# A change to a kernel

A Trainium2 kernel in raw Bass. Each change is traced through the code before it is run; then its result is given, and at the end why.

## The inputs

From the reference program:

~~~python
kernel_name = 'mk_vit_tower_d2_tok_img768_r4_fab26f'
~~~

The reference program's inputs, by name, type and shape:

~~~text
x: float32 [64, 3, 128, 128]
L0_tok_W: float32 [192, 768]
L0_tok_b: float32 [192]
L0_attn_w_qkv: float32 [192, 576]
L0_attn_w_o: float32 [192, 192]
L0_ffn_W_qkv: float32 [576, 192]
L0_ffn_b_qkv: float32 [576]
L0_ffn_W_gate: float32 [8, 192]
L0_ffn_b_gate: float32 [8]
L0_ffn_A: float32 [8, 16, 192]
L0_ffn_B_lora: float32 [8, 576, 16]
L0_ffn_W_proj: float32 [192, 192]
L0_ffn_b_proj: float32 [192]
L1_attn_qkv_w: float32 [576, 192]
L1_attn_out_w: float32 [192, 192]
L1_attn_anchor_q: float32 [1, 12, 192]
L1_attn_w_local: float32 []
L1_attn_w_stride: float32 []
L1_attn_w_global: float32 []
L1_ffn_Wg: float32 [3, 192]
L1_ffn_W1: float32 [3, 192, 768]
L1_ffn_b1: float32 [3, 768]
L1_ffn_W2: float32 [3, 768, 192]
L1_ffn_b2: float32 [3, 192]
~~~

## The kernel

This version passes the check below. Parts that the changes do not touch are left out, as marked.

~~~python
from contextlib import ExitStack
from collections import namedtuple
import numpy as np
import concourse.bass as bass
from concourse import mybir
F32 = mybir.dt.float32
F32R = mybir.dt.float32r
BF16 = mybir.dt.bfloat16
ALU = mybir.AluOpType
ACT = mybir.ActivationFunctionType
AX = mybir.AxisListType
BATCH, CHANNELS, IMAGE, PATCH = 64, 3, 128, 16
SEQ = (IMAGE // PATCH) ** 2
TOKENS = BATCH * SEQ
D, HEADS = 192, 12
HD = D // HEADS
D_IN = PATCH * PATCH * CHANNELS
KIN = D_IN // 128
TILE = 128
GROUP = 4
GT = GROUP * TILE
STEPS = TOKENS // GT
HALF = D // 2
VAUG = HD + 1
LORA_EXPERTS, RANK, LORA_SCALE = 8, 16, 2.0
GATE = LORA_EXPERTS + LORA_EXPERTS * RANK
TERMS = ((0, 0), (1, 1), (0, 2), (1, 3), (2, 0), (3, 1))
WINDOW, STRIDE, ANCHORS = 12, 3, 12
HG = 4
NHG = HEADS // HG
AROWS = HG * ANCHORS
EXPERTS, FF = 3, 768
MF = FF // 128
LN_EPS, NORM_MIN = 1e-5, 1e-6
CHOICE = 11
MASKED = -1e30
BANK = 512
C_ID = 0
C_BAND = C_ID + 128
C_COS = C_BAND + 128
C_SIN = C_COS + 4 * 2 * HEADS
C_STRIDE = C_SIN + 4 * 2 * HEADS
C_PAD = C_STRIDE + 1
C_HEAD = C_PAD + 1
C_TRI = C_HEAD + HG
C_HALFNEG = C_TRI + 64
C_MEAN = C_HALFNEG + 1
C_END = C_MEAN + 128
def build(nc, a):
    ctx = ExitStack()
    with ctx:
        def sb(name, shape, dt=F32):
            return ctx.enter_context(nc.sbuf_tensor(name, shape, dt))
        def sem(name):
            return ctx.enter_context(nc.semaphore(name))
        def sems(prefix, names):
            return namedtuple(prefix.rstrip("_"), names)(*(sem(prefix + n) for n in names.split()))
# ... lines 58 to 62 left out
        qkv_w = [sb(f"qkv_w{i}", [HALF + 1, 4, 3 * D], F32R) for i in range(3)]
        out_w = [sb(f"out_w{i}", [128, 2, D]) for i in range(3)]
        gate_w = sb("gate_w", [HALF + 1, 4, GATE], F32R)
        qkv_b = sb("qkv_b", [128, 3 * D])
        lora_up = sb("lora_up", [128, 3 * D])
# ... lines 68 to 75 left out
        ident = cst[:, C_ID:C_ID + 128]
# ... lines 77 to 81 left out
        head_rows = cst[:, C_HEAD:C_HEAD + HG]
# ... lines 83 to 95 left out
        qk = sb("qk", [128, GROUP, 2 * HEADS, 32])
# ... lines 97 to 127 left out
        down = spare[:, GROUP * GATE:GROUP * (GATE + 128)].rearrange("p (t n) -> p t n", t=GROUP)
        down_t = spare[:, GROUP * (GATE + 128):].rearrange("p (t n) -> p t n", t=GROUP)
        o_glob = spare[:, 0:GROUP * D].rearrange("p (t n) -> p t n", t=GROUP)
        o_str = spare[:, GROUP * D:2 * GROUP * D].rearrange("p (t n) -> p t n", t=GROUP)
        v_tok = o = ln
        BLOCKS = 2 * HEADS * SEQ
        q_t = arena[:, 0:2 * NHG * TILE].rearrange("p (s g n) -> p s g n", s=2, g=NHG)
        k_blk = arena[:, 768:768 + 2 * BLOCKS].rearrange("p (s b g n) -> p s b g n", s=2, b=2, g=NHG)
# ... lines 136 to 143 left out
        QK_AT = 2 * EXPERTS * FF
# ... lines 145 to 147 left out
        GATE_AT = QK_AT + 18 * D
        gate_raw = arena[0:HALF + 1, GATE_AT:GATE_AT + 2 * GATE].rearrange("p (c n) -> p c n", c=2)
        TOP_AT = GATE_AT + 2 * GATE
        top_raw = arena[0:HALF + 1, TOP_AT:TOP_AT + 8].rearrange("p (c n) -> p c n", c=2)
        ANC_AT = TOP_AT + 8
        anc_km = arena[:, ANC_AT:ANC_AT + NHG * AROWS].rearrange("p (g n) -> p g n", g=NHG)
        BM_AT = ANC_AT + NHG * AROWS
        anc_bm = arena[0:AROWS, BM_AT:BM_AT + NHG * 128].rearrange("p (g n) -> p g n", g=NHG)
        anc_ke = spare[:, 0:NHG * AROWS].rearrange("p (g n) -> p g n", g=NHG)
        anc_be = spare[0:AROWS, 144:144 + NHG * 128].rearrange("p (g n) -> p g n", g=NHG)
        rot_a = spare[0:HALF, 528:720].rearrange("p (u s f) -> p u s f", s=2, f=4)
        rot_b = spare[0:HALF, 720:912].rearrange("p (u s f) -> p u s f", s=2, f=4)
        split_w = ((qkv_raw[1], qkv_w[1]), (gate_raw, gate_w), (qkv_raw[2], qkv_w[2]), (qkv_raw[0], qkv_w[0]),
                   (w1_raw, w1), (top_raw, top_w))
        ps = [ctx.enter_context(nc.psum_tensor(f"ps{i}", [128, 4 * BANK], F32)) for i in range(2)]
        def slot(n, cols):
            return ps[n // 2][:, n % 2 * 2 * BANK:n % 2 * 2 * BANK + cols]
        def la_out(t):
            at = ((0, 3), (1, 3)) if t % 2 == 0 else ((t // 2, 0), (t // 2, 1))
            return [ps[s][:, k * BANK:(k + 1) * BANK] for s, k in at]
        x_loaded, tok_w_loaded, weights_loaded, mlp_w_loaded, stored = (
            sem(n) for n in "x_loaded tok_w_loaded weights_loaded mlp_w_loaded stored".split())
        setup = sem("setup")
        setup_anchor_exp, setup_anchor_relu = sem("setup_anchor_exp"), sem("setup_anchor_relu")
        rotated = sem("rotated")
        setup_dve, setup_band_exp = sem("setup_dve"), sem("setup_band_exp")
        tok_mm, embedded = sem("tok_mm"), sem("embedded")
        LN = [sems(f"ln{i}_", "stats aggr eps rstd shift high full split turned copied") for i in range(4)]
        AT = [sems(f"at{i}_", "qkv copied laid turned q_copied k_laid scores max shifted exp sums inv normed "
                              "probs_turned probs_copied av") for i in range(2)]
        w_high, w_low = sem("w_high"), sem("w_low")
        OUT = [sems(f"out{i}_", "turned copied mm added") for i in range(3)]
        RT = sems("route_", "mm copied chain shifted exp down turned turned_copied")
        LA = sems("la_", "qkv relu copied strided heads turned turned_copied blocks local local_masked kv kvb "
                         "kvc anchors anchor_n anchor_i ao globals gbd out qsum n_loc n_max "
                         "n_inv n_w loc glob str sum1 sum2")
        ML = sems("ml_", "gate gathered mean logits chain shifted exp biased acc0 acc1 up gelu outputs down")
        block = ctx.enter_context(nc.Block())
        N_W = 17
        @block.sync
        def _(sp):
# ... lines 189 to 192 left out
            for dst, src in ([(qkv_raw[i], f"qkv_w{i}") for i in range(3)] + [(gate_raw, "gate_w")]
                             + [(out_w[i][:, :, :], f"out_w{i}") for i in range(3)]
                             + [(causal[:, :], "causal"), (identb[:, :], "identb"), (lora_up[:, :], "lora_up"),
                                (anc_k[:, :, :], "anc_k"), (anc_b[:, :, :], "anc_b"), (band_w[:, :], "band_w"),
                                (anc_km, "anc_km"), (anc_bm, "anc_bm"), (qkv_b[:, :], "qkv_b")]):
                sp.dma_start(dst, a[src]).then_inc(weights_loaded, 16)
            for dst, src in ((w1_raw, "w1"), (w2[:, :, :, :], "w2"), (top_raw, "top_w"), (b2[:, :, :], "b2")):
                sp.dma_start(dst, a[src]).then_inc(mlp_w_loaded, 16)
            def step(i, last):
                for s in AT:
                    sp.wait_ge(s.copied, i * GROUP + GROUP)
                    for b in range(2):
                        for e in range(2):
                            sp.dma_start(vals[64 * e:64 * e + 64, :, b, e, :],
                                         v_tok[64 * b:64 * b + 64, :, e * HALF:(e + 1) * HALF]).then_inc(s.laid, 16)
                if not last:
                    sp.wait_ge(LA.out, i * GROUP + GROUP)
                    sp.dma_start(x_t, a["x"][bass.ds(i + 1, 1)].rearrange("o p k n -> (o p) k n")).then_inc(x_loaded, 16)
                for t in range(GROUP):
                    sp.wait_ge(ML.down, i * GROUP + (t + 2))
                    sp.dma_start(a["out"][bass.ds(i * GROUP + t, 1)].rearrange("o p n -> (o p) n"),
                                 h[:, t, :]).then_inc(stored, 16)
# ... lines 215 to 219 left out
        def _(pe):
            def bank(t, k, n=BANK):
                return ps[t % 2][:, k * BANK:k * BANK + n]
            def tok(t):
                return slice(t * TILE, (t + 1) * TILE)
            def products(dst, act_cols, w, w_cols, bias_row, stop=True):
                for n, (x_c, w_c) in enumerate(TERMS):
                    rows = slice(0, HALF + (1 if bias_row and x_c == 1 else 0))
                    mm = pe.matmul(dst, ln_t[rows, x_c, act_cols], w[rows, w_c, w_cols], start=(n == 0),
                                   stop=stop and n == len(TERMS) - 1)
                return mm
            def turn_heads(dst, t):
                for c in range(6):
                    mm = pe.transpose(dst[:, c // NHG * BANK + c % NHG * TILE:][:, 0:TILE],
                                      qk[:, t, 4 * c:4 * c + 4, :].rearrange("p a b -> p (a b)"), ident)
                return mm
            def attention(s, o_s, out_wt, causal_mask, bias_row):
                def turn(t):
                    pe.wait_ge(s.copied, done[t])
                    if t >= 2:
                        pe.wait_ge(s.q_copied, done[t - 2])
                        pe.wait_ge(s.k_laid, done[t - 2])
                    else:
                        pe.wait_ge(s.copied, done[2])
                    turn_heads(slot(t % 2, 2 * BANK), t).then_inc(s.turned, 1)
                def scores(t):
                    dst = slot(2 + t % 2, HEADS * SEQ)
                    pe.wait_ge(s.q_copied, done[t])
                    pe.wait_ge(s.k_laid, done[t])
                    pe.wait_ge(*(s.shifted, done[t - 2]) if t >= 2 else (s.copied, done[3]))
                    if causal_mask:
                        for n in (0, BANK):
                            cols = slice(n, min(n + BANK, HEADS * SEQ))
                            pe.matmul(dst[:, cols], identb[:, :], causal[:, 0:cols.stop - n], start=True, stop=False,
                                      skip_group_check=True)
                    for g in range(NHG):
                        for b in range(2):
                            mm = pe.matmul(dst[64 * b:64 * b + 64, g * HG * SEQ:(g + 1) * HG * SEQ],
                                           q_t[:, t % 2, g, b * SEQ:(b + 1) * SEQ], k_blk[:, t % 2, b, g, :],
                                           start=not causal_mask, stop=True, skip_group_check=True)
                    mm.then_inc(s.scores, 1)
                def turn_probs(t):
                    dst = slot(t % 2, 6 * TILE)
                    pe.wait_ge(s.normed, done[t])
                    pe.wait_ge(*(s.probs_copied, done[t - 2]) if t >= 2 else (s.k_laid, done[t + 2]))
                    for c in range(6):
                        mm = pe.transpose(dst[:, c * TILE:(c + 1) * TILE], prob[:, t, c * TILE:(c + 1) * TILE], ident)
                    mm.then_inc(s.probs_turned, 1)
                def weigh_values(t):
                    dst = slot(2 + t % 2, 2 * TILE)
                    pe.wait_ge(s.probs_copied, done[t])
                    pe.wait_ge(*(o_s.copied, done[t - 2]) if t >= 2 else (s.shifted, done[t + 2]))
                    if t == 0:
                        pe.wait_ge(s.laid, laid)
# ... lines 274 to 298 left out
            def project(o_s, out_wt, bias_row):
                for t in range(GROUP):
                    pe.wait_ge(o_s.copied, done[t])
                    if t >= 2:
                        pe.wait_ge(o_s.added, done[t - 2])
                    rows = slice(0, 65 if bias_row else 64)
                    pe.matmul(bank(t, 1, D), o_t[:, 0, tok(t)], out_wt[:, 0, :], start=True, stop=False)
                    pe.matmul(bank(t, 1, D), o_t[rows, 1, tok(t)], out_wt[rows, 1, :],
                              start=False, stop=True).then_inc(o_s.mm, 1)
            def norm_stage(s):
                for t in range(GROUP):
                    pe.wait_ge(s.split, done[t])
                    if t >= 2:
                        pe.wait_ge(s.copied, done[t - 2])
                    for c in range(4):
                        mm = pe.transpose(bank(t, 0)[0:HALF, c * TILE:(c + 1) * TILE],
                                          ln_s[:, t, c // 2, c % 2 * HALF:(c % 2 + 1) * HALF], ident)
                    mm.then_inc(s.turned, 1)
            def qkv_stage(s, norm, w, lora):
                for t in range(GROUP):
                    pe.wait_ge(*((RT.turned_copied if lora else norm.copied), done[t]))
                    pe.wait_ge(*(s.copied, done[t - 2]) if t >= 2
                               else ((RT.turned_copied if lora else norm.copied), done[t + 2]))
                    for k, cols in enumerate((slice(0, 2 * D), slice(2 * D, 3 * D))):
                        dst = bank(t, k, cols.stop - cols.start)
                        mm = products(dst, tok(t), w, cols, False, stop=not lora)
                        if lora:
                            mm = pe.matmul(dst, down_t[:, t, :], lora_up[:, cols], start=False, stop=True)
                    mm.then_inc(s.qkv, 1)
            pe.wait_ge(tok_w_loaded, 32)
            with pe.Fori(0, STEPS) as i:
                base = pe.snap(i * GROUP + 1)
                done = [pe.snap(i * GROUP + t + 1) for t in range(GROUP)]
                laid = pe.snap(i * 64 + 64)
                pe.wait_ge(x_loaded, pe.snap(i * 16 + 16))
                for t in range(GROUP):
                    pe.wait_ge(*(embedded, done[t - 2]) if t >= 2 else (ML.down, base))
                    for k in range(KIN):
                        mm = pe.matmul(bank(t, 1, D), x_t[:, k, tok(t)], tok_w[:, k, :],
                                       start=(k == 0), stop=(k == KIN - 1))
                    mm.then_inc(tok_mm, 1)
                pe.wait_ge(weights_loaded, 16 * N_W)
                pe.wait_ge(mlp_w_loaded, 16 * 4)
                pe.wait_ge(setup, 6)
                pe.wait_ge(w_low, len(split_w))
                pe.wait_ge(setup_dve, 11)
                norm_stage(LN[0])
                qkv_stage(AT[0], LN[0], qkv_w[0], False)
                attention(AT[0], OUT[0], out_w[0], True, False)
                norm_stage(LN[1])
                for t in range(GROUP):
                    pe.wait_ge(LN[1].copied, done[t])
                    pe.wait_ge(*(RT.copied, done[t - 2]) if t >= 2 else (LN[1].copied, done[t + 2]))
                    products(bank(t, 0, GATE), tok(t), gate_w, slice(0, GATE), True).then_inc(RT.mm, 1)
                for t in range(GROUP):
                    pe.wait_ge(RT.down, done[t])
                    pe.wait_ge(*(RT.turned_copied, done[t - 2]) if t >= 2 else (RT.copied, done[t + 2]))
                    pe.transpose(bank(t, 0, TILE), down[:, t, :], ident).then_inc(RT.turned, 1)
                qkv_stage(AT[1], LN[1], qkv_w[1], True)
                attention(AT[1], OUT[1], out_w[1], False, True)
                norm_stage(LN[2])
                w = qkv_w[2]
                for t in range(GROUP):
                    pe.wait_ge(LN[2].copied, done[t])
                    pe.wait_ge(*(LA.copied, done[t - 2]) if t >= 2 else (LN[2].copied, done[t + 2]))
                    products(bank(t, 0, 2 * D), tok(t), w, slice(0, 2 * D), False)
                    products(bank(t, 1, D), tok(t), w, slice(2 * D, 3 * D), False).then_inc(LA.qkv, 1)
                for t in range(GROUP):
                    pe.wait_ge(LA.heads, done[t])
                    pe.wait_ge(*(LA.turned_copied, done[t - 2]) if t >= 2 else (LA.copied, done[t + 2]))
                    turn_heads(ps[t % 2], t).then_inc(LA.turned, 1)
                for t in range(GROUP):
                    pe.wait_ge(LA.strided, done[t])
# ... lines 372 to 381 left out
                def local(t):
                    pe.wait_ge(LA.turned_copied, done[t])
                    pe.wait_ge(LA.blocks, done[t])
                    if t >= 2:
                        pe.wait_ge(LA.local_masked, done[t - 2])
                    else:
                        pe.wait_ge(LA.turned_copied, done[t + 2])
                        pe.wait_ge(LA.kvb, done[t + 2])
                    for g in range(NHG):
                        mm = pe.matmul(bank(t, g), qk_t[:, t, NHG + g, :], q_blk[:, t % 2, g, :], start=True, stop=True)
                    mm.then_inc(LA.local, 1)
                def anchors(t):
                    pe.wait_ge(LA.kvc, done[t])
                    pe.wait_ge(*(LA.ao, done[t - 2]) if t >= 2 else (LA.kvb, done[t + 2]))
                    for g in range(NHG):
                        mm = pe.matmul(bank(t, 3)[0:AROWS, g * 34:(g + 1) * 34], anc_k[:, g, :],
                                       kvc[:, t, g, :, :].rearrange("p b v -> p (b v)"),
                                       start=True, stop=True, skip_group_check=True)
                    mm.then_inc(LA.anchors, 1)
                def global_states(t):
                    pe.wait_ge(LA.ao, done[t])
                    pe.wait_ge(*(LA.gbd, done[t - 2]) if t >= 2 else (LA.ao, done[t + 2]))
                    for g in range(NHG):
                        mm = pe.matmul(bank(t, 3)[:, g * 34:(g + 1) * 34], anc_b[:, g, :],
                                       ao[:, t, 2 * g:2 * g + 2, :].rearrange("p b v -> p (b v)"),
                                       start=True, stop=True, skip_group_check=True)
                    mm.then_inc(LA.globals, 1)
                def three_bands(t):
                    loc, lin = la_out(t)
                    pe.wait_ge(LA.gbd, done[3 if t == 0 else t])
                    pe.wait_ge(LA.local_masked, done[(0, 2, 2, 3)[t]])
                    if t == 2:
# ... lines 414 to 438 left out
                for t in range(GROUP):
# ... lines 440 to 442 left out
                    pe.transpose(bank(t, 2)[:, 0:TILE], o[:, t, 0:128], ident)
                    pe.transpose(bank(t, 2)[0:64, TILE:2 * TILE], o[:, t, 128:D], ident).then_inc(OUT[2].turned, 1)
                project(OUT[2], out_w[2], False)
                norm_stage(LN[3])
                for t in range(GROUP):
                    pe.wait_ge(LN[3].copied, done[t])
                    if t >= 2:
                        pe.wait_ge(ML.gathered, done[t - 2])
                    products(bank(t, 2, 4), tok(t), top_w, slice(0, 4), False).then_inc(ML.gate, 1)
                units = pe.snap(i * (EXPERTS * MF))
                for u in range(EXPERTS * MF):
                    if u >= 2:
                        pe.wait_ge(ML.gelu, units + (u - 1))
                    if u == 2:
                        pe.wait_ge(ML.gathered, done[3])
                        pe.matmul(bank(0, 2, GROUP * 4), image_mean, tok_lg[:, :, :].rearrange("p t n -> p (t n)"),
                                  start=True, stop=True).then_inc(ML.mean, GROUP)
                    for n, (x_c, w_c) in enumerate(TERMS):
                        rows = slice(0, HALF + (x_c == 1))
# ... lines 462 to 465 left out
                for t in range(GROUP):
                    if t >= 2:
                        pe.wait_ge(ML.down, pe.snap(i * GROUP + t))
                    for e in range(EXPERTS):
                        for m in range(MF):
# ... lines 471 to 474 left out
        def _(act):
            def bank(t, k, n=BANK):
                return ps[t % 2][:, k * BANK:k * BANK + n]
            def tok(t):
                return slice(t * TILE, (t + 1) * TILE)
            def copy_norm(s):
                for t in range(GROUP):
                    act.wait_ge(s.turned, done[t])
                    act.activation(ln_t[0:HALF, :, tok(t)], bank(t, 0)[0:HALF, :].rearrange("p (c n) -> p c n", c=4),
                                   ACT.Copy).then_inc(s.copied, 1)
            def copy_out(t, src, ready, copied):
                act.wait_ge(ready, done[t])
                act.activation(o_t[:, 0, tok(t)], src[:, 0:TILE], ACT.Copy)
                act.activation(o_t[0:64, 1, tok(t)], src[0:64, TILE:2 * TILE], ACT.Copy).then_inc(copied, 1)
            def split_high(s):
                for t in range(GROUP):
                    act.wait_ge(s.shift, done[t])
                    act.activation(ln_s[:, t, 0, :].bitcast(F32R), h[:, t, :], ACT.Identity,
                                   bias=neg_mr[:, t:t + 1], scale=rstd[:, t:t + 1]).then_inc(s.high, 1)
            def attention(s, o_s):
                def copy_q(t):
                    act.wait_ge(s.turned, done[t])
                    if t >= 2:
                        act.wait_ge(s.scores, done[t - 2])
                    act.activation(q_t[:, t % 2, :, :].rearrange("p g n -> p (g n)"), slot(t % 2, NHG * TILE),
                                   ACT.Copy).then_inc(s.q_copied, 1)
                def exponentials(t):
                    act.wait_ge(s.shifted, done[t])
                    act.activation(prob[:, t, :], prob[:, t, :], ACT.Exp, scale=HD ** -0.5).then_inc(s.exp, 1)
                def copy_probs(t):
                    act.wait_ge(s.probs_turned, done[t])
                    if t >= 2:
                        act.wait_ge(s.av, done[t - 2])
                    act.activation(prob_t[:, t % 2, :, :].rearrange("p c n -> p (c n)"), slot(t % 2, 6 * TILE),
                                   ACT.Copy).then_inc(s.probs_copied, 1)
                def copy_output(t):
                    copy_out(t, slot(2 + t % 2, 2 * TILE), s.av, o_s.copied)
                copy_q(0)
                copy_q(1)
                copy_q(2)
                exponentials(0)
                copy_q(3)
                exponentials(1)
                copy_probs(0)
                exponentials(2)
                copy_probs(1)
                exponentials(3)
                copy_output(0)
                copy_probs(2)
                copy_output(1)
                copy_probs(3)
                copy_output(2)
                copy_output(3)
# ... lines 528 to 532 left out
            for raw, w in split_w:
                if raw is qkv_raw[0]:
                    act.wait_ge(rotated, 4)
                if raw is w1_raw:
                    act.wait_ge(mlp_w_loaded, 16 * 4)
                act.activation(w[:, 0:2, :], raw, ACT.Copy).then_inc(w_high, 1)
            act.wait_ge(w_low, len(split_w))
            act.wait_ge(setup, 6)
            with act.Fori(0, STEPS) as i:
# ... lines 542 to 544 left out
                for t in range(GROUP):
                    act.wait_ge(AT[0].qkv, done[t])
                    act.activation(qk[:, t, :, 0:HD], bank(t, 0, 2 * D).rearrange("p (u f) -> p u f", f=HD), ACT.Copy)
                    act.activation(v_tok[:, t, :], bank(t, 1, D), ACT.Copy).then_inc(AT[0].copied, 1)
                attention(AT[0], OUT[0])
                split_high(LN[1])
                copy_norm(LN[1])
                for t in range(GROUP):
                    act.wait_ge(RT.mm, done[t])
                    act.activation(gates[:, t, :], bank(t, 0, GATE), ACT.Copy).then_inc(RT.copied, 1)
                act.wait_ge(RT.shifted, done[GROUP - 1])
                act.activation(lgt[:, :, :], lgt[:, :, :], ACT.Exp).then_inc(RT.exp, GROUP)
                for t in range(GROUP):
                    act.wait_ge(RT.turned, done[t])
                    act.activation(down_t[:, t, :], bank(t, 0, TILE), ACT.Copy).then_inc(RT.turned_copied, 1)
                attention(AT[1], OUT[1])
                split_high(LN[2])
                copy_norm(LN[2])
                for t in range(GROUP):
                    act.wait_ge(LA.qkv, done[t])
                    act.activation(fe[:, t, :], bank(t, 0, 2 * D), ACT.Exp)
                    act.activation(fr[:, t, :], bank(t, 0, 2 * D), ACT.Relu).then_inc(LA.relu, 1)
                    act.activation(vcat[:, t, 0, :, 0:HD], bank(t, 1, D).rearrange("p (u f) -> p u f", f=HD),
                                   ACT.Copy).then_inc(LA.copied, 1)
                for t in range(GROUP):
                    act.wait_ge(LA.turned, done[t])
                    act.activation(qk_t[:, t, :, :].rearrange("p (s g) n -> p s (g n)", s=2),
                                   ps[t % 2][:, 0:2 * BANK].rearrange("p (s n) -> p s n", s=2)[:, :, 0:NHG * TILE],
                                   ACT.Copy).then_inc(LA.turned_copied, 1)
                for t in range(GROUP):
                    copy_out(t, bank(t, 2), OUT[2].turned, OUT[2].copied)
                split_high(LN[3])
                copy_norm(LN[3])
                for t in range(GROUP):
                    act.wait_ge(ML.gate, done[t])
                    act.activation(tok_lg[:, t, :], bank(t, 2, 4), ACT.Copy).then_inc(ML.gathered, 1)
                units = act.snap(i * (EXPERTS * MF))
                for u in range(EXPERTS * MF):
                    act.wait_ge(ML.up, units + (u + 1))
                    act.activation(hid[:, u, :], bank(u, 0), ACT.Gelu).then_inc(ML.gelu, 1)
                    if u == 1:
                        act.wait_ge(ML.mean, done[3])
                        act.activation(tlg[:, :, :].rearrange("p t n -> p (t n)"), bank(0, 2, GROUP * 4),
                                       ACT.Copy).then_inc(ML.logits, GROUP)
                    if u == 4:
                        act.wait_ge(ML.shifted, done[3])
                        act.activation(lgt[:, :, 0:EXPERTS], lgt[:, :, 0:EXPERTS], ACT.Exp).then_inc(ML.exp, GROUP)
        @block.gpsimd
        def _(pool):
# ... lines 594 to 601 left out
            def root(s):
                for p in range(0, GROUP, 2):
                    pool.wait_ge(s.eps, done[p + 1])
                    pool.tensor_tensor(rstd[:, p:p + 2], var_eps[:, p:p + 2], half_neg.to_broadcast([128, 2]),
                                       ALU.pow).then_inc(s.rstd, 2)
            def divide(s):
                for t in range(GROUP):
                    weights = prob[:, t, :].rearrange("p (h k) -> p h k", h=HEADS)
                    pool.wait_ge(s.inv, done[t])
                    pool.tensor_tensor(weights, weights, row_inv[:, t, :].unsqueeze(2)
                                       .to_broadcast([128, HEADS, SEQ]), ALU.mult).then_inc(s.normed, 1)
            with pool.Fori(0, STEPS) as i:
                done = [pool.snap(i * GROUP + t + 1) for t in range(GROUP)]
# ... lines 615 to 636 left out
        def _(dve):
            def bank(t, k, n=BANK):
                return ps[t % 2][:, k * BANK:k * BANK + n]
            def all_tiles():
                return range(GROUP)
            def norm_stage(s, mm, src, added):
                def add(t):
                    dve.wait_ge(mm, done[t])
                    dve.tensor_tensor(h[:, t, :], bank(t, 1, D), src(t), ALU.add).then_inc(added, 1)
                def count(t):
                    dve.wait_ge(added, done[t])
                    dve.bn_stats(stats[:, t, :], h[:, t, :]).then_inc(s.stats, 1)
                def join(p):
                    for t in (p, p + 1):
                        dve.bn_aggr(mean_var[:, t, :], stats[:, t, :]).then_inc(s.aggr, 1)
                def add_eps(p):
                    dve.wait_ge(s.aggr, done[p + 1])
                    dve.tensor_scalar(var_eps[:, p:p + 2], mean_var[:, p:p + 2, 1], LN_EPS, None,
                                      ALU.add).then_inc(s.eps, 2)
                def shift(p):
                    dve.wait_ge(s.rstd, done[p + 1])
                    dve.scalar_tensor_tensor(out=neg_mr[:, p:p + 2], in0=mean_var[:, p:p + 2, 0], scalar=-1.0,
                                             in1=rstd[:, p:p + 2], op0=ALU.mult, op1=ALU.mult).then_inc(s.shift, 2)
                def normalise(t):
                    dve.tensor_scalar(ln[:, t, :], h[:, t, :], mean_var[:, t, 0:1], rstd[:, t:t + 1],
                                      ALU.subtract, ALU.mult).then_inc(s.full, 1)
                def low(t):
                    dve.wait_ge(s.high, done[t])
                    dve.wait_ge(s.full, done[t])
                    dve.tensor_tensor(ln_s[:, t, 1, :].bitcast(F32R), ln[:, t, :], ln_s[:, t, 0, :],
                                      ALU.subtract).then_inc(s.split, 1)
                add(0)
                add(1)
                count(0)
                count(1)
                add(2)
                dve.wait_ge(s.stats, done[1])
                add(3)
                join(0)
                count(2)
                count(3)
                dve.wait_ge(s.stats, done[3])
                add_eps(0)
                join(2)
                add_eps(2)
                shift(0)
                normalise(0)
                normalise(1)
                shift(2)
                low(0)
                low(1)
                normalise(2)
                normalise(3)
                low(2)
                low(3)
            def attention(s):
                def lay_k(t):
                    dve.wait_ge(s.turned, done[t])
                    if t >= 2:
                        dve.wait_ge(s.scores, done[t - 2])
                    k_in = slot(t % 2, 2 * BANK)[:, BANK:BANK + NHG * TILE].rearrange("p (g n) -> p g n", g=NHG)
                    for b in range(2):
                        cells = [128, NHG, HG, SEQ]
                        op = dve.tensor_tensor(
                            k_blk[:, t % 2, b, :, :].rearrange("p g (j n) -> p g j n", j=HG),
                            k_in[:, :, b * SEQ:(b + 1) * SEQ].unsqueeze(2).to_broadcast(cells),
                            head_rows.unsqueeze(1).unsqueeze(3).to_broadcast(cells), ALU.mult)
                    op.then_inc(s.k_laid, 1)
                def shift(t):
                    scores = slot(2 + t % 2, HEADS * SEQ).rearrange("p (h k) -> p h k", h=HEADS)
                    dve.wait_ge(s.scores, done[t])
                    dve.tensor_reduce(row_max[:, t, :], scores, AX.X, ALU.max).then_inc(s.max, 1)
                    dve.wait_ge(s.max, done[t])
                    dve.tensor_tensor(prob[:, t, :].rearrange("p (h k) -> p h k", h=HEADS), scores,
                                      row_max[:, t, :].unsqueeze(2).to_broadcast([128, HEADS, SEQ]),
                                      ALU.subtract).then_inc(s.shifted, 1)
                def sums(t):
                    dve.wait_ge(s.exp, done[t])
                    dve.tensor_reduce(row_sum[:, t, :], prob[:, t, :].rearrange("p (h k) -> p h k", h=HEADS),
                                      AX.X, ALU.add).then_inc(s.sums, 1)
                    dve.wait_ge(s.sums, done[t])
                    dve.reciprocal(row_inv[:, t, :], row_sum[:, t, :]).then_inc(s.inv, 1)
                lay_k(0)
                lay_k(1)
                shift(0)
                lay_k(2)
                shift(1)
                sums(0)
                lay_k(3)
                sums(1)
                shift(2)
                shift(3)
                sums(2)
                sums(3)
            def choose(logits, n, keep, factor, s):
                cells = [128, GROUP, n, n]
                lower = tri[:, 0:n, 0:n].unsqueeze(1).to_broadcast(cells)
                rivals = logits.unsqueeze(2).to_broadcast(cells)
# ... lines 735 to 739 left out
                dve.tensor_tensor(ties[:, :, n8, n8], rivals, own, ALU.is_equal).then_inc(s.chain, 1)
                dve.wait_ge(s.chain, at + 1)
                dve.tensor_tensor(lgt[:, :, n8], logits, lgt_m[:, :].unsqueeze(2).to_broadcast([128, GROUP, n]),
                                  ALU.subtract).then_inc(s.shifted, GROUP)
                dve.wait_ge(s.chain, at + 3)
                dve.tensor_tensor(ties[:, :, n8, n8], ties[:, :, n8, n8], lower, ALU.mult).then_inc(s.chain, 1)
                dve.wait_ge(s.chain, at + 4)
                dve.tensor_tensor(above[:, :, n8, n8], above[:, :, n8, n8], ties[:, :, n8, n8],
                                  ALU.add).then_inc(s.chain, 1)
                dve.wait_ge(s.chain, at + 5)
                dve.tensor_reduce(rank[:, :, n8], above[:, :, n8, n8], AX.X, ALU.add).then_inc(s.chain, 1)
                dve.wait_ge(s.chain, at + 6)
                dve.tensor_scalar(picked[:, :, n8], rank[:, :, n8], keep - 0.5, factor, ALU.is_lt,
                                  ALU.mult).then_inc(s.chain, 1)
                dve.wait_ge(s.exp, done[GROUP - 1])
                dve.tensor_reduce(lgt_s[:, :], lgt[:, :, n8], AX.X, ALU.add).then_inc(s.chain, 1)
                dve.wait_ge(s.chain, at + 7)
                dve.tensor_tensor(picked[:, :, n8], picked[:, :, n8], lgt[:, :, n8], ALU.mult).then_inc(s.chain, 1)
                dve.wait_ge(s.chain, at + 8)
                dve.reciprocal(lgt_i[:, :], lgt_s[:, :]).then_inc(s.chain, 1)
                dve.wait_ge(s.chain, at + 10)
                dve.tensor_tensor(picked[:, :, n8], picked[:, :, n8],
                                  lgt_i[:, :].unsqueeze(2).to_broadcast([128, GROUP, n]), ALU.mult)\
                    .then_inc(s.chain, 1)
                dve.wait_ge(s.chain, at + 11)
            dve.wait_ge(weights_loaded, 16 * N_W)
            for c in range(2):
# ... lines 767 to 771 left out
                dve.tensor_tensor(rot_a[:, :, 0, :], pair[:, :, 0, :], cos, ALU.mult)
                dve.tensor_tensor(rot_a[:, :, 1, :], pair[:, :, 1, :], cos, ALU.mult).then_inc(rotated, 1)
                dve.wait_ge(rotated, 2 * c + 1)
                dve.tensor_tensor(pair[:, :, 0, :], rot_a[:, :, 0, :], rot_b[:, :, 0, :], ALU.add)
# ... lines 776 to 782 left out
            for x, e, m in ((anc_k, anc_ke, anc_km), (anc_b, anc_be, anc_bm)):
# ... lines 784 to 786 left out
                dve.scalar_tensor_tensor(out=x[:, :, :], in0=x[:, :, :], scalar=0.0, in1=e,
                                         op0=ALU.max, op1=ALU.add).then_inc(setup_dve, 1)
                dve.wait_ge(setup_dve, n + 1)
                dve.tensor_tensor(x[:, :, :], x[:, :, :], m, ALU.mult).then_inc(setup_dve, 1)
            dve.wait_ge(setup_band_exp, 1)
            dve.tensor_reduce(band_s[:, 1:2], band_w[:, :], AX.X, ALU.add).then_inc(setup_dve, 1)
            dve.wait_ge(setup_dve, 9)
            dve.reciprocal(band_s[:, 2:3], band_s[:, 1:2]).then_inc(setup_dve, 1)
            dve.wait_ge(setup_dve, 10)
            dve.tensor_scalar(band_w[:, :], band_w[:, :], band_s[:, 2:3], None, ALU.mult).then_inc(setup_dve, 1)
            dve.wait_ge(setup_dve, 11)
            dve.memset(band_s[:, 3:4], 0.0).then_inc(ML.down, 1)
            dve.memset(band_s[:, 0:1], 0.0).then_inc(stored, 16)
            for n, (raw, w) in enumerate(split_w):
# ... lines 801 to 805 left out
            with dve.Fori(0, STEPS) as i:
# ... lines 807 to 810 left out
                norm_stage(LN[1], OUT[0].mm, lambda t: h[:, t, :], OUT[0].added)
                dve.wait_ge(RT.copied, done[GROUP - 1])
                choose(gates[:, :, 0:LORA_EXPERTS], LORA_EXPERTS, 2, LORA_SCALE, RT)
                for t in all_tiles():
                    dve.tensor_tensor(down[:, t, :].rearrange("p (n r) -> p n r", r=RANK),
                                      gates[:, t, LORA_EXPERTS:].rearrange("p (n r) -> p n r", r=RANK),
                                      picked[:, t, :].unsqueeze(2).to_broadcast([128, LORA_EXPERTS, RANK]),
                                      ALU.mult).then_inc(RT.down, 1)
                for t in all_tiles():
                    dve.wait_ge(AT[1].qkv, done[t])
                    dve.tensor_tensor(qk[:, t, :, 0:HD], bank(t, 0, 2 * D).rearrange("p (u f) -> p u f", f=HD),
                                      qkv_b[:, 0:2 * D].rearrange("p (u f) -> p u f", f=HD), ALU.add)
                    dve.tensor_tensor(v_tok[:, t, :], bank(t, 1, D), qkv_b[:, 2 * D:], ALU.add).then_inc(AT[1].copied, 1)
                attention(AT[1])
                norm_stage(LN[2], OUT[1].mm, lambda t: h[:, t, :], OUT[1].added)
                for t in all_tiles():
                    dve.wait_ge(LA.relu, done[t])
                    dve.scalar_tensor_tensor(out=qk[:, t, :, 0:HD], in0=fe[:, t, :].rearrange("p (u f) -> p u f", f=HD),
                                             scalar=1.0, in1=fr[:, t, :].rearrange("p (u f) -> p u f", f=HD),
                                             op0=ALU.min, op1=ALU.add).then_inc(LA.heads, 1)
                for t in all_tiles():
                    dve.wait_ge(LA.heads, done[t])
                    dve.tensor_reduce(qf_sum[:, t, :], qk[:, t, 0:HEADS, 0:HD], AX.X, ALU.add).then_inc(LA.qsum, 1)
                for t in all_tiles():
                    dve.wait_ge(LA.kv, done[t])
# ... lines 836 to 847 left out
                def mask(t):
                    dve.wait_ge(LA.local, done[t])
                    if t >= 2:
                        dve.wait_ge(LA.out, done[t - 2])
                    dve.tensor_tensor(loc_t[:, t % 2, :, :],
                                      ps[t % 2][:, 0:HEADS * TILE].rearrange("p (h n) -> p h n", h=HEADS),
                                      band.unsqueeze(1).to_broadcast([128, HEADS, TILE]),
                                      ALU.mult).then_inc(LA.local_masked, 1)
                def anchor_outputs(t):
                    anc = bank(t, 3)[0:AROWS, 0:2 * NHG * VAUG].rearrange("p (u v) -> p u v", v=VAUG)
                    dve.wait_ge(LA.anchors, done[t])
                    dve.tensor_scalar(ao_n[:, t, :], anc[:, :, HD], NORM_MIN, None, ALU.max).then_inc(LA.anchor_n, 1)
                    dve.wait_ge(LA.anchor_n, done[t])
                    dve.reciprocal(ao_i[:, t, :], ao_n[:, t, :]).then_inc(LA.anchor_i, 1)
                    dve.wait_ge(LA.anchor_i, done[t])
                    dve.tensor_tensor(ao[:, t, :, 0:HD], anc[:, :, 0:HD],
                                      ao_i[:, t, :].unsqueeze(2).to_broadcast([AROWS, 2 * NHG, HD]),
                                      ALU.mult).then_inc(LA.ao, 1)
                def lay_globals(t):
                    dve.wait_ge(LA.globals, done[t])
                    dve.wait_ge(LA.kvc, done[t])
                    for b in range(2):
                        op = dve.tensor_tensor(
                            kvb[:, t, b, :, 0, :, :],
                            bank(t, 3, 2 * NHG * VAUG).rearrange("p (g b v) -> p g b v", b=2, v=VAUG)[:, :, b, :]
                            .unsqueeze(2).to_broadcast([128, NHG, HG, VAUG]),
                            head_rows.unsqueeze(1).unsqueeze(3).to_broadcast([128, NHG, HG, VAUG]), ALU.mult)
                    op.then_inc(LA.gbd, 1)
# ... lines 876 to 894 left out
                    def weigh(dst, src, k, s):
                        dve.tensor_tensor(dst, src, nrm_w[:, t, k, :].unsqueeze(2).to_broadcast([128, HEADS, HD])
                                          if k == 0 else nrm_w[:, t, k, :].rearrange("p (g h) -> p g h", h=HG)
                                          .unsqueeze(3).to_broadcast([128, NHG, HG, HD]), ALU.mult).then_inc(s, 1)
# ... lines 899 to 939 left out
def kernel(**inp):
# ... lines 941 to 948 left out
    def halves(w, bias=None):
        out = np.zeros((HALF + 1, 2, w.shape[1]), one)
        out[0:HALF, 0], out[0:HALF, 1] = w[0:HALF], w[HALF:]
        if bias is not None:
            out[HALF, 1] = bias
        return out
    def by_head(w):
        return w.reshape(w.shape[0], 3, HEADS, HD)
    def softmax_columns(w):
        b = by_head(w)
        v = b[:, 2].reshape(-1, HEADS // 2, 2, HD).transpose(0, 2, 3, 1).reshape(-1, HEADS, HD)
        return np.concatenate([b[:, 0], b[:, 1], v], 1).reshape(w.shape[0], 3 * D)
    def rows_128(w, bias=None):
        out = np.zeros((128, 2, D), one)
        out[:, 0], out[0:64, 1] = w[0:128], w[128:]
        if bias is not None:
            out[64, 1] = bias
        return out
    lora_up = f["L0_ffn_B_lora"].transpose(0, 2, 1).reshape(128, 3 * D)
# ... lines 968 to 982 left out
    theta = (np.tile(np.arange(HEADS, dtype=one), 2)[:, None] * freq[None, :]).astype(one).reshape(-1)
# ... lines 984 to 995 left out
    arrays = {
# ... lines 997 to 1003 left out
        "causal": np.tile(causal, (1, BANK // SEQ)).astype(ml_dtypes.bfloat16), "identb": np.eye(128).astype(ml_dtypes.bfloat16),
# ... lines 1005 to 1014 left out
    for name, v in arrays.items():
        v = np.ascontiguousarray(v)
        feed["in_" + name] = v
        aps[name] = nc.dram_tensor("in_" + name, v.shape, mybir.dt.from_np(v.dtype), kind="ExternalInput").ap()
    aps["out"] = nc.dram_tensor("out_h", (TOKENS // TILE, TILE, D), F32, kind="ExternalOutput").ap()
# ... lines 1020 to 1023 left out
~~~

## The check

Each version is built for the chip and then run in the instruction-level simulator with its race detector on. The run must end, and the outputs must be finite and agree with the reference within bounds. A version can fail by a data race, a semaphore race, a deadlock, NaN or inf, wrong values, a read of memory that it has not written, or a refusal by the build. The simulator fills memory that was never written with NaN and refuses most reads of bytes that still belong to an earlier tile.

## Change 1, to the kernel above

~~~diff
--- before.py
+++ after.py
@@ -162,6 +162,9 @@
         ps = [ctx.enter_context(nc.psum_tensor(f"ps{i}", [128, 4 * BANK], F32)) for i in range(2)]
         def slot(n, cols):
             return ps[n // 2][:, n % 2 * 2 * BANK:n % 2 * 2 * BANK + cols]
+        def lora_bank(t, k, n):
+            at = (t // 2 * 2 + k) * BANK
+            return ps[t % 2][:, at:at + n]
         def la_out(t):
             at = ((0, 3), (1, 3)) if t % 2 == 0 else ((t // 2, 0), (t // 2, 1))
             return [ps[s][:, k * BANK:(k + 1) * BANK] for s, k in at]
@@ -238,14 +241,16 @@
                     pe.wait_ge(s.copied, done[t])
                     if t >= 2:
                         pe.wait_ge(s.q_copied, done[t - 2])
-                        pe.wait_ge(s.k_laid, done[t - 2])
+                        if t == 2:
+                            pe.wait_ge(s.k_laid, done[1])
                     else:
                         pe.wait_ge(s.copied, done[2])
                     turn_heads(slot(t % 2, 2 * BANK), t).then_inc(s.turned, 1)
                 def scores(t):
                     dst = slot(2 + t % 2, HEADS * SEQ)
                     pe.wait_ge(s.q_copied, done[t])
-                    pe.wait_ge(s.k_laid, done[t])
+                    if t % 2 == 0:
+                        pe.wait_ge(s.k_laid, done[t + 1])
                     pe.wait_ge(*(s.shifted, done[t - 2]) if t >= 2 else (s.copied, done[3]))
                     if causal_mask:
                         for n in (0, BANK):
@@ -261,7 +266,7 @@
                 def turn_probs(t):
                     dst = slot(t % 2, 6 * TILE)
                     pe.wait_ge(s.normed, done[t])
-                    pe.wait_ge(*(s.probs_copied, done[t - 2]) if t >= 2 else (s.k_laid, done[t + 2]))
+                    pe.wait_ge(*(s.probs_copied, done[t - 2]) if t >= 2 else ((s.k_laid, s.q_copied)[t], done[3]))
                     for c in range(6):
                         mm = pe.transpose(dst[:, c * TILE:(c + 1) * TILE], prob[:, t, c * TILE:(c + 1) * TILE], ident)
                     mm.then_inc(s.probs_turned, 1)
@@ -314,17 +319,6 @@
                         mm = pe.transpose(bank(t, 0)[0:HALF, c * TILE:(c + 1) * TILE],
                                           ln_s[:, t, c // 2, c % 2 * HALF:(c % 2 + 1) * HALF], ident)
                     mm.then_inc(s.turned, 1)
-            def qkv_stage(s, norm, w, lora):
-                for t in range(GROUP):
-                    pe.wait_ge(*((RT.turned_copied if lora else norm.copied), done[t]))
-                    pe.wait_ge(*(s.copied, done[t - 2]) if t >= 2
-                               else ((RT.turned_copied if lora else norm.copied), done[t + 2]))
-                    for k, cols in enumerate((slice(0, 2 * D), slice(2 * D, 3 * D))):
-                        dst = bank(t, k, cols.stop - cols.start)
-                        mm = products(dst, tok(t), w, cols, False, stop=not lora)
-                        if lora:
-                            mm = pe.matmul(dst, down_t[:, t, :], lora_up[:, cols], start=False, stop=True)
-                    mm.then_inc(s.qkv, 1)
             pe.wait_ge(tok_w_loaded, 32)
             with pe.Fori(0, STEPS) as i:
                 base = pe.snap(i * GROUP + 1)
@@ -343,18 +337,37 @@
                 pe.wait_ge(w_low, len(split_w))
                 pe.wait_ge(setup_dve, 11)
                 norm_stage(LN[0])
-                qkv_stage(AT[0], LN[0], qkv_w[0], False)
+                for t in range(GROUP):
+                    pe.wait_ge(LN[0].copied, done[t])
+                    pe.wait_ge(*(AT[0].copied, done[t - 2]) if t >= 2 else (LN[0].copied, done[t + 2]))
+                    products(bank(t, 0, 2 * D), tok(t), qkv_w[0], slice(0, 2 * D), False)
+                    products(bank(t, 1, D), tok(t), qkv_w[0], slice(2 * D, 3 * D), False).then_inc(AT[0].qkv, 1)
                 attention(AT[0], OUT[0], out_w[0], True, False)
                 norm_stage(LN[1])
                 for t in range(GROUP):
                     pe.wait_ge(LN[1].copied, done[t])
                     pe.wait_ge(*(RT.copied, done[t - 2]) if t >= 2 else (LN[1].copied, done[t + 2]))
                     products(bank(t, 0, GATE), tok(t), gate_w, slice(0, GATE), True).then_inc(RT.mm, 1)
+                def base_qk(t):
+                    products(lora_bank(t, 0, 2 * D), tok(t), qkv_w[1], slice(0, 2 * D), False, stop=False)
+                def base_v(t):
+                    products(lora_bank(t, 1, D), tok(t), qkv_w[1], slice(2 * D, 3 * D), False, stop=False)
+                for t in range(3):
+                    if t < 2:
+                        pe.wait_ge(RT.copied, done[t + 2])
+                    base_qk(t)
+                    base_v(t)
                 for t in range(GROUP):
                     pe.wait_ge(RT.down, done[t])
-                    pe.wait_ge(*(RT.turned_copied, done[t - 2]) if t >= 2 else (RT.copied, done[t + 2]))
-                    pe.transpose(bank(t, 0, TILE), down[:, t, :], ident).then_inc(RT.turned, 1)
-                qkv_stage(AT[1], LN[1], qkv_w[1], True)
+                    mm = pe.transpose(ps[1][:, 3 * BANK + t * TILE:3 * BANK + (t + 1) * TILE], down[:, t, :], ident)
+                mm.then_inc(RT.turned, GROUP)
+                base_qk(3)
+                pe.wait_ge(RT.turned_copied, done[3])
+                base_v(3)
+                for t in range(GROUP):
+                    pe.matmul(lora_bank(t, 0, 2 * D), down_t[:, t, :], lora_up[:, 0:2 * D], start=False, stop=True)
+                    pe.matmul(lora_bank(t, 1, D), down_t[:, t, :], lora_up[:, 2 * D:], start=False,
+                              stop=True).then_inc(AT[1].qkv, 1)
                 attention(AT[1], OUT[1], out_w[1], False, True)
                 norm_stage(LN[2])
                 w = qkv_w[2]
@@ -496,8 +509,17 @@
                     act.wait_ge(s.turned, done[t])
                     if t >= 2:
                         act.wait_ge(s.scores, done[t - 2])
-                    act.activation(q_t[:, t % 2, :, :].rearrange("p g n -> p (g n)"), slot(t % 2, NHG * TILE),
-                                   ACT.Copy).then_inc(s.q_copied, 1)
+                    op = act.activation(q_t[:, t % 2, :, :].rearrange("p g n -> p (g n)"), slot(t % 2, NHG * TILE),
+                                   ACT.Copy)
+                    if t % 2 == 0:
+                        op.then_inc(s.q_copied, 1)
+                        return
+                    for j in range(HG):
+                        op = act.activation(k_blk[:, 1, :, :, j * SEQ:(j + 1) * SEQ].rearrange("p b g n -> p g b n"),
+                                            slot(1, 2 * BANK)[:, BANK:BANK + NHG * TILE]
+                                            .rearrange("p (g b n) -> p g b n", g=NHG, b=2),
+                                            ACT.Copy, scale=head_rows[:, j:j + 1])
+                    op.then_inc(s.q_copied, 1)
                 def exponentials(t):
                     act.wait_ge(s.shifted, done[t])
                     act.activation(prob[:, t, :], prob[:, t, :], ACT.Exp, scale=HD ** -0.5).then_inc(s.exp, 1)
@@ -554,9 +576,9 @@
                     act.activation(gates[:, t, :], bank(t, 0, GATE), ACT.Copy).then_inc(RT.copied, 1)
                 act.wait_ge(RT.shifted, done[GROUP - 1])
                 act.activation(lgt[:, :, :], lgt[:, :, :], ACT.Exp).then_inc(RT.exp, GROUP)
-                for t in range(GROUP):
-                    act.wait_ge(RT.turned, done[t])
-                    act.activation(down_t[:, t, :], bank(t, 0, TILE), ACT.Copy).then_inc(RT.turned_copied, 1)
+                act.wait_ge(RT.turned, done[3])
+                act.activation(down_t.rearrange("p t n -> p (t n)"), ps[1][:, 3 * BANK:],
+                               ACT.Copy).then_inc(RT.turned_copied, GROUP)
                 attention(AT[1], OUT[1])
                 split_high(LN[2])
                 copy_norm(LN[2])
@@ -701,7 +723,7 @@
                             k_blk[:, t % 2, b, :, :].rearrange("p g (j n) -> p g j n", j=HG),
                             k_in[:, :, b * SEQ:(b + 1) * SEQ].unsqueeze(2).to_broadcast(cells),
                             head_rows.unsqueeze(1).unsqueeze(3).to_broadcast(cells), ALU.mult)
-                    op.then_inc(s.k_laid, 1)
+                    op.then_inc(s.k_laid, 2)
                 def shift(t):
                     scores = slot(2 + t % 2, HEADS * SEQ).rearrange("p (h k) -> p h k", h=HEADS)
                     dve.wait_ge(s.scores, done[t])
@@ -717,12 +739,10 @@
                     dve.wait_ge(s.sums, done[t])
                     dve.reciprocal(row_inv[:, t, :], row_sum[:, t, :]).then_inc(s.inv, 1)
                 lay_k(0)
-                lay_k(1)
                 shift(0)
                 lay_k(2)
                 shift(1)
                 sums(0)
-                lay_k(3)
                 sums(1)
                 shift(2)
                 shift(3)
@@ -818,9 +838,9 @@
                                       ALU.mult).then_inc(RT.down, 1)
                 for t in all_tiles():
                     dve.wait_ge(AT[1].qkv, done[t])
-                    dve.tensor_tensor(qk[:, t, :, 0:HD], bank(t, 0, 2 * D).rearrange("p (u f) -> p u f", f=HD),
+                    dve.tensor_tensor(qk[:, t, :, 0:HD], lora_bank(t, 0, 2 * D).rearrange("p (u f) -> p u f", f=HD),
                                       qkv_b[:, 0:2 * D].rearrange("p (u f) -> p u f", f=HD), ALU.add)
-                    dve.tensor_tensor(v_tok[:, t, :], bank(t, 1, D), qkv_b[:, 2 * D:], ALU.add).then_inc(AT[1].copied, 1)
+                    dve.tensor_tensor(v_tok[:, t, :], lora_bank(t, 1, D), qkv_b[:, 2 * D:], ALU.add).then_inc(AT[1].copied, 1)
                 attention(AT[1])
                 norm_stage(LN[2], OUT[1].mm, lambda t: h[:, t, :], OUT[1].added)
                 for t in all_tiles():
~~~

### Trace

1. Hunks in order.
 - `lora_bank(t, k, n)`: new view, `ps[t % 2]`, bank `t // 2 * 2 + k`.
 - PE `turn`: `k_laid` is waited only at t=2, value `done[1]`.
 - PE `scores`: `k_laid` only for even t, value `done[t + 1]`.
 - PE `turn_probs`: t=0 waits `k_laid`, t=1 waits `q_copied`, both at `done[3]`.
 - `qkv_stage` removed, inlined for `AT[0]`.
 - LoRA path: base products left open in eight banks; four transposes into ps1 bank 3; one `RT.turned` increment of 4; LoRA matmuls afterwards.
 - ACT `copy_q`: odd t also writes `k_blk[:, 1]` from `slot(1)`, with scale `head_rows[:, j:j+1]`.
 - ACT: a single `down_t` copy of 512 columns, `RT.turned_copied` += 4.
 - DVE: `lay_k` increments by 2; calls 1 and 3 are removed.
 - DVE: `AT[1]` evacuation reads `lora_bank`.

2. The map of `lora_bank`. Tile 0: ps0 banks 0,1. Tile 1: ps1 banks 0,1. Tile 2: ps0 banks 2,3. Tile 3: ps1 banks 2,3. Widths of 384 and 192 fit 512. All eight banks are distinct except that the transposes borrow ps1 bank 3, columns 0 to 511.

3. Are the earlier contents of those banks finished with? `RT.mm` used bank 0 of ps0 (tiles 0, 2) and ps1 (tiles 1, 3). `pe.wait_ge(RT.copied, done[t + 2])` gives 3 at t=0, so tile 2's read is done before ps0 bank 0 is rewritten, and 4 at t=1 for ps1 bank 0. Bank 1 held `project` output, read by DVE `add`; PE later waited `LN[1].split` for all tiles, which follows those adds. ps0 banks 2,3 held turned probabilities, and ps1 banks 2,3 held scores and the attention output. PE's `project` waited `o_s.copied` to `done[3]`, which stands behind those ACT reads (queues strict FIFO). Closed.

4. Can an open group lose its partial sums? The Trainium skill's PSUM page states that a `first_mm` matmul clears written-bits over its whole bank and quadrants. Base groups for tiles 0 to 2 occupy six other banks. The transposes hit ps1 bank 3 while `base_qk(3)` has not begun and uses bank 2 anyway. `base_v(3)` starts bank 3 only after `pe.wait_ge(RT.turned_copied, done[3])`, so the ACT copy is over. The later `start=False` matmuls then add to bits set by the base products. No other start falls in those banks before the stop. Sums survive.

5. `RT` counts, step i: `RT.turned` goes 4i to 4i+4 on the last transpose; ACT waits 4i+4. The page on TensorE says matmuls complete in program order, so the last increment covers all four. ACT copies `ps[1][:, 3 * BANK:]`, 512 columns, into `down_t` of 4*128 = 512. PE waits 4i+4 before any use of `down_t`. While ACT reads bank 3, PE writes `base_qk(3)` into bank 2: no shared bank. `base_qk` needs `ln_t`; the gate loop has waited `LN[1].copied` to `done[3]`.

6. Could the new PE order block `RT.down`? DVE's `choose` needs `RT.copied` and `RT.exp`, from ACT after `RT.mm` only. PE's base products wait on `RT.copied` alone. No cycle.

7. Does attention reuse the moved banks too soon? `turn(0)` writes ps0 banks 0,1 (tile 0) and `turn(1)` ps0 banks 2,3 (tile 2). Both wait `s.copied` at `done[2]`, i.e. tiles 0 to 2 evacuated. `scores(0)` writes ps1 banks 0,1 (tile 1), `scores(1)` ps1 banks 2,3 (tile 3); both wait `(s.copied, done[3])`. The map fits. DVE evacuates tile t while PE finishes tile t+1 in other banks.

8. Counts of `k_laid`, step i: `lay_k(0)` makes 4i+2, `lay_k(2)` makes 4i+4. `turn(2)` waits 4i+2, `scores(0)` 4i+2, `scores(2)` 4i+4, `turn_probs(0)` 4i+4. At i=0 these are 2, 2, 4, 4; in the last step, i=7, 30, 30, 32. One engine increments, and each step ends on a multiple of 4. Values agree.

9. Odd tiles: is `k_blk[:, 1]` complete before use? `copy_q(1)` puts the `q_copied` increment on the last of four scaled copies, after the q copy; ACT is strict FIFO. `scores(1)` waits `q_copied` at 4i+2, `scores(3)` at 4i+4. `turn(3)` overwrites `slot(1)` after 4i+2, so all five ACT reads are over. `turn_probs(1)` overwrites it after 4i+4. `copy_q(3)` rewrites `k_blk[:, 1]` after `s.scores` at 4i+2, past `scores(1)`.

10. `turn_probs(0)` no longer sees a direct wait for `copy_q(2)` nearby. `normed` follows `exponentials(0)`, issued on ACT after `copy_q(2)`; `k_laid` at 4i+4 covers the DVE reader. Closed.

11. Shapes and legality. Output `k_blk[:, 1, :, :, j*64:(j+1)*64]` permuted is [128,3,2,64]; the input is 384 columns as g=3, b=2, n=64. DVE formerly wrote cell (b, g, j, n) as `k_in[g, b*64+n] * head_rows[j]`; the ACT form computes the same product, and j=0..3 covers all 256 columns. The ScalarE page allows a per-partition [128,1] scale and a PSUM source. Does Copy take a pointer scale? The Trainium skill lists scale for ACTIVATE generally and speaks of special Copy operand handling without naming a refusal; some residual build risk remains.

12. New writer of `k_blk[:, 1]`: can an older access to the arena be unfinished? ACT's first write waits `s.turned`. For `AT[0]` that is behind PE's earlier work and `LN[0].split` from DVE; for `AT[1]` it is behind DVE's `AT[1].copied` and PE's `AT[0]` scores. Setup readers are behind `w_low`. `head_rows` lies in `cst`, whose loading lines are left out; PE's `weights_loaded` and `setup` waits precede `turned`.

13. Concurrent PSUM readers: for even t ACT reads bank 0 and DVE bank 1 of the slot; for odd t ACT reads both. No conflict.

14. Deadlock in attention: `copy_q(3)` needs `turned` 4 and `scores` 2; `turn(3)` needs `q_copied` 2. `lay_k(2)` needs `turned` 3 and `scores` 1; `turn(2)` needs only `copy_q(0)` and `lay_k(0)`. `scores(2)` needs `shifted` 1. DVE's `sums(1)` needs `exponentials(1)`, after `copy_q(3)` as before. The PE call order is left out, yet the removed waits only loosen PE's and DVE's sides.

15. Weighing: no fault was found. The riskiest new access is ACT's write of `k_blk[:, 1]`, closed by `op.then_inc(s.q_copied, 1)` on the last copy and the `q_copied` wait in `scores`. The borrowed bank is closed by `pe.wait_ge(RT.turned_copied, done[3])`. The forecast is a pass, with slight doubt over the Copy scale operand.

Verdict before the run: it passes the check (chance of passing: 87 in 100).

### Result

The version passed the check.

## Why change 1 passed

A near version failed with a data race:

~~~text
PsumBankConflict: PSUM bank conflict (core 0): Activation READ(ps0) and the earlier DVE READ(ps0) both use PSUM bank 1, partitions 0-31, and nothing orders them: the earlier instruction is DVE instruction #56 and engine Activation is only synchronized with DVE instructions through #55.
Prior Instruction I-1946 : DVE TensorTensor wait:S[at0_turned]>=R[DVE_tmp_1891] out=[dt.float32@arena_set+768:[[9216, 128], [1, 768]]] in=[dt.float32@ps0_set+512:[[2048, 128], [128, 3], [0, 4], [1, 64]], dt.float32@cst_set+450:[[647, 128], [0, 3], [1, 4], [0, 64]]] op=AluOpType.mult  update:S[at0_k_laid]++1
[cut]
~~~

From that version to this one (the hunks that bear on the fault; 3 others are left out):

~~~diff
--- before.py
+++ after.py
@@ -508,10 +510,13 @@
                     if t >= 2:
                         act.wait_ge(s.scores, done[t - 2])
-                    act.activation(q_t[:, t % 2, :, :].rearrange("p g n -> p (g n)"), slot(t % 2, NHG * TILE),
+                    op = act.activation(q_t[:, t % 2, :, :].rearrange("p g n -> p (g n)"), slot(t % 2, NHG * TILE),
                                    ACT.Copy)
+                    if t % 2 == 0:
+                        op.then_inc(s.q_copied, 1)
+                        return
                     for j in range(HG):
-                        op = act.activation(k_blk[:, t % 2, 1, :, j * SEQ:(j + 1) * SEQ],
-                                            slot(t % 2, 2 * BANK)[:, BANK:BANK + NHG * TILE]
-                                            .rearrange("p (g n) -> p g n", g=NHG)[:, :, SEQ:],
+                        op = act.activation(k_blk[:, 1, :, :, j * SEQ:(j + 1) * SEQ].rearrange("p b g n -> p g b n"),
+                                            slot(1, 2 * BANK)[:, BANK:BANK + NHG * TILE]
+                                            .rearrange("p (g b n) -> p g b n", g=NHG, b=2),
                                             ACT.Copy, scale=head_rows[:, j:j + 1])
                     op.then_inc(s.q_copied, 1)
@@ -713,9 +718,11 @@
                         dve.wait_ge(s.scores, done[t - 2])
                     k_in = slot(t % 2, 2 * BANK)[:, BANK:BANK + NHG * TILE].rearrange("p (g n) -> p g n", g=NHG)
-                    cells = [128, NHG, HG, SEQ]
-                    dve.tensor_tensor(k_blk[:, t % 2, 0, :, :].rearrange("p g (j n) -> p g j n", j=HG),
-                                      k_in[:, :, 0:SEQ].unsqueeze(2).to_broadcast(cells),
-                                      head_rows.unsqueeze(1).unsqueeze(3).to_broadcast(cells),
-                                      ALU.mult).then_inc(s.k_laid, 1)
+                    for b in range(2):
+                        cells = [128, NHG, HG, SEQ]
+                        op = dve.tensor_tensor(
+                            k_blk[:, t % 2, b, :, :].rearrange("p g (j n) -> p g j n", j=HG),
+                            k_in[:, :, b * SEQ:(b + 1) * SEQ].unsqueeze(2).to_broadcast(cells),
+                            head_rows.unsqueeze(1).unsqueeze(3).to_broadcast(cells), ALU.mult)
+                    op.then_inc(s.k_laid, 2)
                 def shift(t):
                     scores = slot(2 + t % 2, HEADS * SEQ).rearrange("p (h k) -> p h k", h=HEADS)
@@ -733,10 +740,8 @@
                     dve.reciprocal(row_inv[:, t, :], row_sum[:, t, :]).then_inc(s.inv, 1)
                 lay_k(0)
-                lay_k(1)
                 shift(0)
                 lay_k(2)
                 shift(1)
                 sums(0)
-                lay_k(3)
                 sums(1)
                 shift(2)
~~~

The place nearest to breaking was K evacuation in `attention`, where ScalarE and VectorE both read `ps0`. The rule is on the PSUM skill page: two engines must not access one bank and 32-partition quadrant at once, reads against reads included.

The near version split each tile's K by `b`. DVE read `k_in[:, :, 0:SEQ]` while ACT read `[:, :, SEQ:]` of the same columns from `BANK` on. Both wait `s.turned`, and ACT's copies had no wait on `k_laid`. The message reports ACT and DVE reads of `ps0` bank 1, partitions 0-31, unordered. Its DVE access, `ps0_set+512` into `arena_set+768`, fits tile 0's `b=0` half. The Activation instruction is cut; likely one of the scaled K copies.

This version splits by tile. `if t % 2 == 0:` with `return` leaves even tiles' K to `lay_k`: ACT reads bank 0 of `slot(0)`, DVE bank 1. For odd tiles ACT reads both banks of `slot(1)`, `ps0` banks 2 and 3, and the calls `lay_k(1)` and `lay_k(3)` are gone.

`op.then_inc(s.k_laid, 2)` keeps the counts at `done[1]` and `done[3]`. Odd K is published by `q_copied`, incremented on the last scaled copy.

On a chip. No chip run of this version is shown, and a pass in the simulator leaves that open.

The trace in hindsight. Step 13 decided it, with steps 8 and 9 for the counts.

Step 6 is false twice. "PE's base products wait on `RT.copied` alone": `base_qk(3)` stands behind the `RT.down` waits, and `base_v(3)` behind `pe.wait_ge(RT.turned_copied, done[3])`. "from ACT after `RT.mm` only": `RT.exp` also needs `RT.shifted` from DVE. No cycle follows, since `choose` issues `shifted` before it waits `s.exp`.

Step 14 says `turn(2)` "needs only `copy_q(0)` and `lay_k(0)`"; it also waits `s.copied` at `done[2]`, which `turn(0)` already required.

Step 3 calls all the earlier reads of ps0 and ps1 banks 2,3 ACT reads; the scores are read by DVE's `shift`, which ACT's `exponentials` waits for through `s.shifted`, so the conclusion holds. Step 10 says `turn_probs(0)` "no longer sees a direct wait for `copy_q(2)`"; the old line waited `(s.k_laid, done[t + 2])`, so it had no such wait before either.

Step 12 (loading of `head_rows`) and step 14 (PE call order) rested on left-out lines. The pass settles step 11's build doubt about Copy with a pointer scale, in the build and simulator.

To carry over. When PSUM evacuation is shared between ScalarE and VectorE, list for each tile the bank and quadrant each engine reads: disjoint columns of one bank still collide unless a semaphore orders the two reads.
